# A change to a kernel

A Trainium2 kernel in raw Bass. Each change is traced through the code before it is run; then its result is given, and at the end why.

## The inputs

The reference program's inputs, by name, type and shape:

~~~text
x: float32 [32, 128, 128]
ctx_768: float32 [32, 128, 96]
mask_BxS2_bk0: bool [32, 128]
L0_attn_Wq: float32 [128, 128]
L0_attn_bq: float32 [128]
L0_attn_Wk: float32 [128, 128]
L0_attn_bk: float32 [128]
L0_attn_Wv: float32 [128, 128]
L0_attn_bv: float32 [128]
L0_attn_Wo: float32 [128, 128]
L0_attn_bo: float32 [128]
L0_xattn_Wq: float32 [128, 128]
L0_xattn_bq: float32 [128]
L0_xattn_Wk: float32 [96, 128]
L0_xattn_bk: float32 [128]
L0_xattn_Wv: float32 [96, 128]
L0_xattn_bv: float32 [128]
L0_xattn_Wo: float32 [128, 128]
L0_xattn_bo: float32 [128]
L0_ffn_router_w: float32 [128, 8]
L0_ffn_router_b: float32 [8]
L0_ffn_routed_w1: float32 [8, 128, 64]
L0_ffn_routed_w3: float32 [8, 128, 64]
L0_ffn_routed_w2: float32 [8, 64, 128]
L0_ffn_shared_w1: float32 [2, 128, 64]
L0_ffn_shared_w3: float32 [2, 128, 64]
L0_ffn_shared_w2: float32 [2, 64, 128]
L1_attn_W_attn: float32 [128, 384]
L1_attn_b_attn: float32 [384]
L1_attn_W_proj: float32 [128, 128]
L1_attn_b_proj: float32 [128]
L1_xattn_ln_x_g: float32 [96]
L1_xattn_ln_x_b: float32 [96]
L1_xattn_ln_l_g: float32 [128]
L1_xattn_ln_l_b: float32 [128]
L1_xattn_qn_g: float32 [64]
L1_xattn_kn_g: float32 [64]
L1_xattn_Wq: float32 [128, 128]
L1_xattn_Wkv: float32 [256, 96]
L1_xattn_Wlkv: float32 [256, 128]
L1_xattn_Wo: float32 [128, 128]
L1_xattn_bo: float32 [128]
L1_ffn_router_w: float32 [128, 8]
L1_ffn_router_b: float32 [8]
L1_ffn_w1: float32 [8, 128, 512]
L1_ffn_b1: float32 [8, 512]
L1_ffn_w2: float32 [8, 512, 128]
L1_ffn_b2: float32 [8, 128]
~~~

## The kernel

This version passes the check below. Parts that the changes do not touch are left out, as marked.

~~~python
from contextlib import ExitStack
import math
import numpy as np
import concourse.bass as bass
from concourse import mybir
F32, F32R, U8, I32 = mybir.dt.float32, mybir.dt.float32r, mybir.dt.uint8, mybir.dt.int32
ACT, ALU, AX = mybir.ActivationFunctionType, mybir.AluOpType, mybir.AxisListType
P = 128
B, D, DC = 32, 128, 96
H, DH = 16, 8
GB = 4
NG = B // GB
GT = GB * P
# ... lines 14 to 25 left out
ROW = P + 2
BLANKS = 4
NOWHERE = 1 << 20
AW = ["q", "q2", "k", "k2", "v", "o"]
ATT = {"self": 0, "cross": 1, "causal": 2}
N_WEIGHTS = 3 * len(AW) * P
COL_LATENT = 3 * 4
COL_V0 = COL_LATENT + 6
COL_RELU = COL_V0 + 1
# ... lines 35 to 42 left out
C_ID, C_ONES, C_MASK = 0, P, 5 * P
# ... lines 44 to 62 left out
def phase_semaphores(nc, ctx, phase, kind):
    numbers = sorted(nc.free_semaphores)[-2 * PHASE_SEMS:]
    own, other = (numbers[i * PHASE_SEMS:(i + 1) * PHASE_SEMS] for i in (phase % 2, 1 - phase % 2))
    free = iter(own)
    def sem(name):
        return ctx.enter_context(nc.semaphore(f"{kind}_{name}", num=next(free)))
    return sem, range(other[0], other[-1] + 1)
def batch_columns(tile, it, n):
    return tile[:, bass.ds(it * (8 * P) + n * P, P)]
def load_setup(nc, x, weights, cols, rows, consts, later, sb, sem, ready, routed):
    with ExitStack() as ctx:
        staged = ctx.enter_context(nc.sbuf_tensor("staged_consts", [P, N_CONST_R], F32))
        staged_w = ctx.enter_context(nc.sbuf_tensor("staged_weights", [P, N_WEIGHTS], F32))
        block = ctx.enter_context(nc.Block())
# ... lines 77 to 80 left out
        def _(sp):
            def load_group(sp, G, done):
                sp.dma_start(sb["x"][:, G * GT:(G + 1) * GT].rearrange("p (b d) -> p b d", d=D),
                             x[G * GB:(G + 1) * GB].rearrange("b p d -> p b d")).then_inc(done, 16)
            sp.dma_start(staged[:, :], consts[:, 0:N_CONST_R]).then_inc(consts_in, 16)
            load_group(sp, 0, x_in)
            sp.dma_start(staged_w[:, :], weights).then_inc(weights_in, 16)
            load_group(sp, 1, x_in)
            for G in range(2, NG):
                load_group(sp, G, ready["x"])
            for name, tile, src in later:
                sp.dma_start(sb[tile][:, :], src).then_inc(ready[name], 16)
            sp.wait_ge(blank_made, 2)
            sp.dma_start(routed.rearrange("(p n r) c -> p n (r c)", p=P, r=BLANKS),
                         sb["blank"][:, :, :].rearrange("p r c -> p (r c)").unsqueeze(1)
                         .broadcast_to([P, N_ROUTED // (P * BLANKS), BLANKS * ROW])).then_inc(ready["blank"], 16)
            sp.wait_ge(x_in, 32)
        @block.gpsimd
        def _(pool):
            pool.memset(sb["head_ones"][:, :, :], 0.0).then_inc(ones_zero, 1)
            pool.memset(sb["blank"][:, :, :], 0.0).then_inc(blank_made, 1)
            pool.wait_ge(blank_made, 1)
            pool.memset(sb["blank"][:, :, P].bitcast(I32), NOWHERE).then_inc(blank_made, 1)
            for m in sb["maxes"]:
                pool.memset(m[:, :], 0.0)
            for v in sb["v"]:
                pool.memset(v[:, :, :, :], 0.0)
            pool.wait_ge(ones_zero, 1)
            for j in range(U):
                pool.memset(sb["head_ones"][:, j, DH * j:DH * (j + 1)], 1.0)
        @block.scalar
        def _(act):
            act.dma_start(sb["const"][:, :], consts[:, N_CONST_R:N_CONST]).then_inc(rows_in, 16)
            act.dma_start(sb["cols"][:, :], cols).then_inc(rows_in, 16)
            act.dma_start(sb["rows"][:, :], rows).then_inc(rows_in, 16)
            w_out = weights.rearrange("p (a n c) -> p a n c", n=len(AW), c=P)[:, :, AW.index("o"), :]
            act.dma_start(sb["w_out"][:, :].rearrange("p (a c) -> p a c", c=P), w_out).then_inc(rows_in, 16)
            act.wait_ge(consts_in, 16)
            act.activation(sb["const_r"][:, :], staged[:, :], ACT.Copy)
            act.activation(sb["ident"][:, :], staged[:, C_ID:C_ID + P], ACT.Copy)
        @block.vector
        def _(dve):
# ... lines 123 to 126 left out
            for name in "qk":
# ... lines 128 to 130 left out
                bias, partner_bias = sb["cols"][:, c:c + 1], sb["cols"][:, c + 1:c + 2]
                dve.tensor_tensor(w, w, table(C_TURN, P), ALU.mult).then_inc(turned, 1)
                dve.tensor_tensor(partner, partner, table(C_TURN + P, P), ALU.mult).then_inc(turned, 1)
                dve.tensor_tensor(bias, bias, table(C_TURN_COL, 1), ALU.mult).then_inc(turned, 1)
# ... lines 135 to 138 left out
                dve.tensor_tensor(bias, bias, partner_bias, ALU.add).then_inc(turned, 1)
                made += 2
            dve.wait_ge(turned, made)
            dve.tensor_copy(sb["w_hi"][:, :], staged_w[:, :]).then_inc(split, 1)
            dve.tensor_copy(sb["rows_hi"][:, :], sb["rows"][:, 0:N_ROWS_R]).then_inc(split, 1)
            dve.wait_ge(split, 2)
            dve.tensor_tensor(sb["w_lo"][:, :], staged_w[:, :], sb["w_hi"][:, :].bitcast(F32), ALU.subtract)
            dve.tensor_tensor(sb["rows_lo"][:, :], sb["rows"][:, 0:N_ROWS_R], sb["rows_hi"][:, :].bitcast(F32), ALU.subtract)
ORDERS = {
    "self": {
        "PE": "T s0 f0 m y f1 q^5 s1 k^6 x^7 w k2^6 q2^5 v^4",
        "ACT": "ln^7 m e0 qh^3 xh^7 kh^5 e1",
        "DVE": "m0 a q^5 mo^10 k^6 m1 xl^7 n v^4 k2^6 q2^5",
# ... lines 152 to 160 stand in the diff
        "PE": "s0 k^5 T m y f0 s1 x^6 f1 w q^5 v^4",
        "ACT": "m kh^5 e0 xh^6 e1 k^6 q^5 ln^7 qh^4",
        "DVE": "m0 mo^8 a m1 xl^6 n v^4",
        "POOL": "rs^7 kl^3 q1 q0 km ql^2 bo^4",
    },
    "latent": {
        "PE": "K+2 C^8 T+0 m+0 w-1 f+0 y-2 X^9 s+1 P+5 o-1",
        "ACT": "v+3 sq+3 ax^8 e-1 ac^7 ln^10 oc-2 cp+4 kh+2",
        "DVE": "mc^12 ss+3 M+0 mx^14 d+2 hc^7 hx^8 sp+0 u+3 kl+2 n-1 a-2",
# ... lines 170 to 176 stand in the diff
    def kind(n):
        return kinds[n // B]
    def of_group(G):
        return kinds[G // NG]
    def weight(G, name, rows=P):
        c = (ATT[of_group(G)] * len(AW) + AW.index(name)) * P
        return sb["w_hi"][0:rows, c:c + P], sb["w_lo"][0:rows, c:c + P]
    def bias(G, name):
        c = ATT[of_group(G)] * 4 + AW.index(name)
        return sb["cols"][:, c:c + 1]
    def rows(G, at):
        c = at + ATT[of_group(G)] * P
        return sb["rows"][:, c:c + P]
# ... lines 190 to 196 left out
    def x_group(G, tile="x"):
        return sb[tile][:, G % NG * GT:(G % NG + 1) * GT]
    S, T = bank[:, 0:2 * GT], bank[:, 2 * GT:6 * GT]
    OM, PB = bank[:, 6 * GT:7 * GT], bank[:, 7 * GT:8 * GT]
    def s_bank(u):
        return S[:, (u % 2) * GT:(u % 2 + 1) * GT].rearrange("p (j k) -> p j k", j=U)
    def t_bank(u):
        return T[:, u * GT:(u + 1) * GT]
    AHEAD = {"T": 0, "f0": 0, "f1": 0, "y": -2, "s0": 2, "s1": 2, "m": 1, "w": -1, "e0": 0, "e1": 0, "x0": 0, "x1": 0,
             "m0": 2, "m1": 2, "n": -1, "a": -2, "mc": 1, "q0": 1, "q1": 1, "km2": 2, "km": 3}
    def steps(engine):
        for n in range(-10, NBT + 2):
            found = []
# ... lines 210 to 215 stand in the diff
                        found.append((place / len(order), number, name, first // GB if lead else first))
            for _, _, name, i in sorted(found):
                yield name, i
    def count(engine, names):
        number = {}
        for name, i in steps(engine):
            if name in names:
# ... lines 223 to 229 stand in the diff
    with ExitStack() as ctx:
        def buf(name, shape, dt=F32):
            return ctx.enter_context(nc.sbuf_tensor(f"{kinds[0]}_{name}", shape, dt))
        sem, used_before = phase_semaphores(nc, ctx, phase, kinds[0])
        stats, mean_var = buf("stats", [P, GB, 6]), buf("mean_var", [P, GB, 2])
        var_eps, rstd, power = buf("var_eps", [P, GB]), buf("rstd", [P, GB]), buf("power", [P, GB])
        shift_ln = buf("shift_ln", [P, GB])
        xn = buf("xn", [P, GB, D])
        x_hi, x_lo = buf("x_hi", [P, GT], F32R), buf("x_lo", [P, GT], F32R)
# ... lines 239 to 244 stand in the diff
        full = [buf(f"full{i}", [P, GT]) for i in range(2)]
        kq_hi = [[buf(f"kq_hi{i}{j}", [P, GT], F32R) for j in range(2)] for i in range(2)]
        kq_lo = [[buf(f"kq_lo{i}{j}", [P, GT], F32R) for j in range(2)] for i in range(2)]
# ... lines 248 to 260 left out
        pb_read = sem("pb_read")
        max_done, clipped = sem("max_done"), sem("clipped")
        recip_done, heads_done, x_kept = sem("recip_done"), sem("heads_done"), sem("x_kept")
        power_done, var_done, rstd_made, rstd_done = (sem("power_done"), sem("var_done"), sem("rstd_made"),
                                                      sem("rstd_done"))
# ... lines 266 to 271 stand in the diff
        def rows_of(u):
            return slice(32 * u, 32 * u + 32)
        def batch_cols(n):
            return slice((n % GB) * P, (n % GB + 1) * P)
        def parts_of(G):
            return max(rounded["kh", G], rounded["qh", G]), max(remainders["kl", G], remainders["ql", G])
        @block.tensor
        def _(pe):
            def split_matmul(out, l, r):
                pe.matmul(out, l[0], r[0], start=True, stop=False)
                pe.matmul(out, l[0], r[1], start=False, stop=False)
                return pe.matmul(out, l[1], r[0], start=False, stop=True)
# ... lines 284 to 293 left out
            def scores(n, pair):
                causal = kind(n) == "causal"
# ... lines 296 to 306 left out
            def key_scores(n):
                causal, clip = kind(n) == "causal", kind(n) == "cross"
# ... lines 309 to 349 left out
            def weigh(n):
# ... lines 351 to 353 left out
                pe.wait_ge(neg_max_done, min(n + 3, NBT))
                pe.wait_ge(pb_read, pb_uses["v", n // GB])
# ... lines 356 to 362 left out
            def bank_free(name, i):
                if pb_uses[name, i] > 1:
                    pe.wait_ge(pb_read, pb_uses[name, i] - 1)
# ... lines 366 to 383 left out
            def project(name, G):
                from_context = of_group(G) == "cross" and name != "q"
                bank_free(name, G)
                hi, lo = (c_hi, c_lo) if from_context else (x_hi, x_lo)
                w = weight(G, name, DC if from_context else P)
                if name == "v":
                    for b in range(GB):
                        cols = slice(b * P, (b + 1) * P)
                        mm = split_matmul(PB[:, cols], (hi[:, cols], lo[:, cols]), w)
# ... lines 393 to 400 stand in the diff
                elif step == "y":
                    out_project(i)
                elif step in ("s0", "s1"):
# ... lines 404 to 415 left out
        def _(act):
            def exps(n, pair):
# ... lines 418 to 420 left out
                act.activation(probs[n % 2][:, 2 * pair:2 * pair + 2, :, :].rearrange("p u j q -> p (u j q)"),
                               T[:, 2 * pair * GT:(2 * pair + 2) * GT], ACT.Exp, scale=scale).then_inc(exp_done, 1)
            def copy_neg_max(n):
# ... lines 424 to 426 left out
                act.activation(neg_max[n % 2][:, :], OM, ACT.Copy).then_inc(neg_max_done, 1)
            def full_free(engine, G, i):
                if G > 0:
                    engine.wait_ge(hi_done, rounded[("kh", "qh")[i], G - 1])
                    engine.wait_ge(lo_done, remainders[("kl", "ql")[i], G - 1])
            def evict(name, G):
# ... lines 433 to 435 left out
                act.activation(full[i][:, :], PB, ACT.Identity, bias=bias(G, name)).then_inc(pb_read, 1)
            def hi_of(G, i):
# ... lines 438 to 441 left out
                else:
                    act.wait_ge(pb_read, pb_uses["kq"[i], G])
                act.activation(kq_hi[i][G % 2][:, :], full[i][:, :], ACT.Copy).then_inc(hi_done, 1)
            def layernorm(G):
# ... lines 446 to 448 left out
                for b in range(GB):
                    op = act.activation(xn[:, b, :], x_of(GB * G + b), ACT.Identity,
                                        scale=rstd[:, b:b + 1], bias=shift_ln[:, b:b + 1])
                op.then_inc(xn_done, 1)
            def round_inputs(G):
                act.wait_ge(x_transposed, G + 1)
                act.activation(x_hi[:, :], PB, ACT.Copy).then_inc(x_hi_done, 1)
# ... lines 456 to 463 stand in the diff
                elif step in ("k", "q"):
                    evict(step, i)
                elif step in ("kh", "qh"):
                    hi_of(i, "kq".index(step[0]))
                elif step == "xh":
                    round_inputs(i)
                elif step == "ch":
# ... lines 471 to 474 left out
        def _(dve):
            def head_max(n, pair):
# ... lines 477 to 480 left out
                dve.tensor_reduce(out.rearrange("p j u -> p u j"), S.rearrange("p (u j k) -> p u j k", u=2, j=U),
                                  AX.X, ALU.max, negate=True).then_inc(max_done, 1)
            def clip_scores(n, pair):
                dve.wait_ge(keyed, 2 * (n - B0) + pair + 1)
                t = T[:, 2 * pair * GT:(2 * pair + 2) * GT]
                dve.tensor_scalar(t, t, CLAMP / scale, -CLAMP / scale, ALU.min, ALU.max).then_inc(clipped, 1)
# ... lines 487 to 493 left out
            def rotate(name, G):
# ... lines 495 to 499 left out
                dve.scalar_tensor_tensor(dst[:, :, :], PB.rearrange("p (b t) -> p b t", t=P), bias(G, name),
                                         (sin if second else cos).unsqueeze(1).broadcast_to([P, GB, P]),
                                         ALU.add, ALU.mult).then_inc(pb_read, 1)
            def values(G):
# ... lines 504 to 511 left out
                op.then_inc(pb_read, 1)
            def moments(G):
                if of_group(G) == "self" and G >= 2:
                    dve.wait_ge(x_ready, 16 * (NG - 2))
                if G >= NG:
                    dve.wait_ge(pb_read, pb_uses["y", GB * (G - NG) + GB - 1])
# ... lines 518 to 526 left out
            def input_lo(G):
                dve.wait_ge(x_hi_done, G + 1)
                dve.tensor_tensor(x_lo[:, :], PB, x_hi[:, :].bitcast(F32), ALU.subtract).then_inc(pb_read, 1)
# ... lines 530 to 536 stand in the diff
                dve.wait_ge(lo_done, remainders[("kl", "ql")[i], G])
                c = 2 * (G % NG) + i
                dve.tensor_reduce(sb["lo_sums"][:, c:c + 1], kq_lo[i][G % 2][:, :].bitcast(F32),
                                  AX.X, ALU.add).then_inc(lo_summed, 1)
            def add_output(n):
# ... lines 542 to 549 stand in the diff
                elif step == "n":
                    normalise(i)
                elif step == "a":
# ... lines 553 to 568 left out
        def _(pool):
# ... lines 570 to 582 left out
            def add_bias(G):
                pool.wait_ge(xn_done, G + 1)
                if of_group(G) == "cross":
                    pool.wait_ge(x_kept, 16 * (G - G0 + 1))
                x = x_group(G)
                pool.tensor_tensor(x, x, rows(G, 0).unsqueeze(1).broadcast_to([P, GB, P]), ALU.add).then_inc(biased, 1)
            def turned(G, i):
                last = max(pb_uses["kq"[i], G], pb_uses[("k2", "q2")[i], G])
                pool.wait_ge(pb_read, last)
                if G > 0:
                    pool.wait_ge(hi_done, rounded[("kh", "qh")[i], G - 1])
# ... lines 594 to 596 left out
            def lo_of(G, i):
                pool.wait_ge(hi_done, rounded[("kh", "qh")[i], G])
                if G > 1:
                    pool.wait_ge(shifted, 2 * (GB * G - GB))
                    if of_group(G - 2) == "cross":
                        pool.wait_ge(lo_summed, sums[("ks", "qs")[i], G - 2])
                pool.tensor_tensor(kq_lo[i][G % 2][:, :], full[i][:, :], kq_hi[i][G % 2][:, :].bitcast(F32),
                                   ALU.subtract).then_inc(lo_done, 1)
            def mask(n, out, src, done):
                pool.tensor_tensor(out[n % 2][:, :, :],
                                   src[(n // GB) % 2][:, batch_cols(n)].bitcast(F32).unsqueeze(1).broadcast_to([P, U, P]),
                                   slots.unsqueeze(2).broadcast_to([P, U, P]), ALU.mult).then_inc(done, 1)
# ... lines 609 to 621 left out
            def clip_max(n):
                pool.wait_ge(max_done, 2 * n + 2)
                pool.sem_inc(passed, 1)
# ... lines 625 to 632 stand in the diff
                elif step in ("q0", "q1"):
                    mask_queries(i, int(step[1]))
                elif step in ("kt", "qt"):
                    turned(i, "kq".index(step[0]))
                elif step in ("km2", "km"):
                    mask_keys(i)
                elif step in ("kl", "ql"):
                    lo_of(i, "kq".index(step[0]))
                elif step == "rs":
# ... lines 642 to 647 stand in the diff
                for G in range(NG):
                    if G0:
                        sp.wait_ge(pb_read, pb_uses["y", B0 - B + GB * G + GB - 1])
                    sp.dma_start(x_group(G, "x_before"), x_group(G)).then_inc(x_kept, 16)
                    if G > 0:
# ... lines 653 to 730 stand in the diff
    H1, H3, GATE, YT, TR, LG = ps[0:2], ps[2:4], ps[4], ps[5], ps[6], ps[7]
    cr = sb["const_r"]
    table = lambda c, n: sb["const"][:, c - N_CONST_R:c - N_CONST_R + n]
    first_wins = table(C_DESCEND, E0).unsqueeze(1).broadcast_to([P, GB, E0])
    router_b = sb["rows"][:, R_ROUTER0:R_ROUTER0 + E0]
    WU = 2 * NB * P
    NH = 3
    with ExitStack() as ctx:
        def buf(name, shape, dt=F32):
            return ctx.enter_context(nc.sbuf_tensor(f"ffn0_{name}", shape, dt))
        sem, used_before = phase_semaphores(nc, ctx, phase, "ffn0")
        raw = sb["raw_ffn0"]
        w_hi, w_lo = buf("w_hi", [P, WU + E0], F32R), buf("w_lo", [P, WU + E0], F32R)
# ... lines 744 to 751 left out
        top, first = buf("top", [P, 2, GB]), buf("first", [P, GB])
# ... lines 753 to 765 left out
        y_summed, y_back = sem("y_summed"), sem("y_back")
        x_hi_done, x_lo_done, e_done, g_done = sem("x_hi_done"), sem("x_lo_done"), sem("e_done"), sem("g_done")
        silu_done, gate_copied, y_copied = sem("silu_done"), sem("gate_copied"), sem("y_copied")
# ... lines 769 to 774 stand in the diff
        def run(engine, slot):
            for n in range(-2, 2):
                slot(0, n)
            with engine.Fori(0, 2) as it:
                for n in range(2, 4):
                    slot(it, n)
            for n in range(6, NG + 1):
                slot(0, n)
        def there(it, G):
            return not isinstance(it, int) or 0 <= G < NG
        def columns(it, G, b=0, width=GT):
            return X[:, bass.ds(it * (2 * GT) + G * GT + b * P, width)]
        def hidden_of(n, k):
            return hidden[k % 2] if k < NB - 1 else hidden[2]
        @block.tensor
        def _(pe):
            def split_matmul(out, l, r, start=True, stop=True):
                pe.matmul(out, l[0], r[0], start=start, stop=False)
                pe.matmul(out, l[0], r[1], start=False, stop=False)
                return pe.matmul(out, l[1], r[0], start=False, stop=stop)
            def weight(c, width=P):
                return w_hi[:, c:c + width], w_lo[:, c:c + width]
            def xs(n, cols=slice(0, GT)):
                return x_hi[n % 2][:, cols], x_lo[n % 2][:, cols]
            def up(it, n, k):
# ... lines 800 to 804 left out
                split_matmul(H1[i % 2][:, :], weight(k * P), xs(n)).then_inc(h1_made, 1)
                if i - 1 > 0:
                    pe.wait_ge(product_done, it * (2 * NB) + (i - 1))
                split_matmul(H3[i % 2][:, :], weight((NB + k) * P), xs(n)).then_inc(h3_made, 1)
# ... lines 809 to 854 left out
            def slot(it, n):
                if there(it, n + 1) and not there(it, n):
                    transpose_x(it, n + 1)
                for k in range(NB):
                    if there(it, n):
                        up(it, n, k)
                        if k < NB - 1:
                            spread_gate(it, n, k)
                    if k == 0 and there(it, n) and there(it, n + 1):
                        transpose_x(it, n + 1)
                    if k >= 2 and there(it, n):
                        down(it, n, k - 2)
                    elif k < 2 and there(it, n - 1):
                        down(it, n - 1, NB + k - 2)
                    if k == 1 and there(it, n + 1):
                        make_logits(it, n + 1)
                    if k == 3 and there(it, n - 1):
                        transpose_back(it, n - 1)
                    if k == NB - 1 and there(it, n + 1):
                        transpose_gates(it, n + 1)
# ... lines 875 to 877 left out
        def _(act):
# ... lines 879 to 892 left out
            def normalise(it, G):
# ... lines 894 to 896 left out
                for b in range(GB):
                    op = act.activation(xn[:, b, :], columns(it, G, b, P), ACT.Identity, bias=shift_ln[:, b:b + 1],
                                        scale=rstd[:, b:b + 1])
                op.then_inc(xn_done, 1)
            def slot(it, n):
                for k in range(NB):
                    if k == 0 and not there(it, n) and there(it, n + 1):
                        input_hi(it, n + 1)
                    if there(it, n):
                        make_silu(it, n, k)
                        if k < NB - 1:
                            copy_gate(it, n, k)
                    if k == 0 and there(it, n) and there(it, n + 1):
                        input_hi(it, n + 1)
                    if k == 1 and there(it, n - 1):
                        act.wait_ge(y_summed, it * (2 * NB) + (NB * n))
                        if n - 1 > 0:
                            act.wait_ge(y_back, it * 2 + (n - 1))
                        copy(y[:, :], YT[:, :], y_copied)
                    if k == 3 and there(it, n + 2):
                        normalise(it, n + 2)
                    if k == NB - 1 and there(it, n + 1):
                        act.wait_ge(g_transposed, it * 2 + (n + 2))
                        if n - 1 >= 0:
                            act.wait_ge(gate_spread, it * (2 * NB - 2) + ((NB - 1) * n))
                        copy(g_parts[(n + 1) % 2][:, :], LG[0:2 * E0, :], g_done)
# ... lines 923 to 932 left out
        def _(dve):
# ... lines 934 to 949 left out
            def route(it, n, steps):
                base = RS * n
                for s in steps:
# ... lines 953 to 958 left out
                    if base + s > 0:
                        dve.wait_ge(routed, it * (2 * RS) + (base + s))
# ... lines 961 to 986 left out
                    elif s == 16:
                        op = dve.tensor_tensor(shares[:, :, :, :], one_hot[:, :, :, :],
                                               two[:, :, :].unsqueeze(3).broadcast_to([P, 2, GB, E0]), ALU.mult)
# ... lines 990 to 992 left out
                        op = dve.tensor_copy(gate_parts[:, :, 0:E0], gates[:, :, :])
                    else:
# ... lines 995 to 1001 stand in the diff
                    dve.wait_ge(shift_done, it * 2 + G)
                for b in range(GB):
                    dve.bn_stats(stats[:, b, :], columns(it, G, b, P)).then_inc(stats_done, 1)
# ... lines 1005 to 1014 left out
            def input_lo(it, n):
                dve.wait_ge(x_hi_done, it * 2 + (n + 1))
                dve.tensor_tensor(x_lo[n % 2][:, :], TR[:, :], x_hi[n % 2][:, :].bitcast(F32), ALU.subtract)\
                    .then_inc(x_lo_done, 1)
            def slot(it, n):
                for k in range(NB):
                    if k == 0 and not there(it, n) and there(it, n + 1):
                        input_lo(it, n + 1)
                    if there(it, n):
                        make_product(it, n, k)
# ... lines 1025 to 1030 stand in the diff
                    if k == 2 and there(it, n + 1):
                        route(it, n + 1, range(7, 13))
                    if k == 2 and there(it, n + 2):
                        shift(it, n + 2)
                    if k == 3 and there(it, n + 1):
                        route(it, n + 1, range(13, RS))
                    if k == NB - 1 and there(it, n - 1):
                        dve.wait_ge(y_back, it * 2 + n)
                        dve.wait_ge(xn_done, it * 2 + n)
                        x = columns(it, n - 1)
                        dve.tensor_tensor(x, TR[:, :], x, ALU.add).then_inc(x_added, 1)
            dve.wait_ge(split, 2)
            dve.tensor_tensor(w_lo[:, 0:WU], raw[:, 0:WU], w_hi[:, 0:WU].bitcast(F32), ALU.subtract)
            dve.tensor_tensor(w_lo[:, WU:], raw[:, 3 * NB * P:], w_hi[:, WU:].bitcast(F32), ALU.subtract).then_inc(split_lo, 1)
            run(dve, slot)
        @block.gpsimd
        def _(pool):
# ... lines 1048 to 1067 left out
            def second_exp(it, n):
                pool.wait_ge(routed, it * (2 * RS) + (RS * n + 13))
# ... lines 1070 to 1072 left out
            def slot(it, n):
                for k in range(NB):
                    if k >= 1 and there(it, n):
                        gate_hidden(it, n, k - 1)
                    if k == 1 and there(it, n + 2):
                        reciprocal_deviation(it, n + 2)
                    if k == 2 and there(it, n + 1):
                        second_exp(it, n + 1)
            pool.sem_clear(used_before)
# ... lines 1082 to 1085 left out
def relu_experts(nc, phase, sb, ps, ready, w, routed, returned, out):
    X = sb["x"]
# ... lines 1088 to 1091 left out
    PB = 2 * GB
# ... lines 1093 to 1102 left out
    NX, NY, NW = 8, 4, 4
    with ExitStack() as ctx:
        def buf(name, shape, dt=F32):
            return ctx.enter_context(nc.sbuf_tensor(f"relu_{name}", shape, dt))
        sem, used_before = phase_semaphores(nc, ctx, phase, "relu")
# ... lines 1108 to 1111 left out
        rows = [buf(f"rows{i}", [P, 2, GB, ROW]) for i in range(4)]
        x_t = [buf(f"x_t{i}", [P, GT]) for i in range(2)]
        logits, rest, match = buf("logits", [P, PB, E1]), buf("rest", [P, PB, E1]), buf("match", [P, PB, E1])
        top, first = buf("top", [P, 2, PB]), buf("first", [P, PB])
# ... lines 1116 to 1118 left out
        base, ranked, chosen = buf("base", [P, E1]), buf("ranked", [P, PB, E1]), buf("chosen", [P, 2, PB, E1])
        place = buf("place", [P, 2, PB])
        place_i = [buf(f"place_i{i}", [P, 2, PB], I32) for i in range(2)]
        count, fill = buf("count", [P, E1]), buf("fill", [P, E1, E1])
# ... lines 1123 to 1131 left out
        w_hi = [buf(f"w_hi{i}", [P, F1], F32R) for i in range(2)]
        w_lo = [buf(f"w_lo{i}", [P, F1], F32R) for i in range(2)]
# ... lines 1134 to 1147 left out
        y_summed, y_t_done, y_back, y_done = sem("y_summed"), sem("y_t_done"), sem("y_back"), sem("y_done")
        y_sent = [sem(f"y_sent{i}") for i in range(NY)]
# ... lines 1150 to 1154 left out
        block = ctx.enter_context(nc.Block())
        @block.tensor
        def _(pe):
# ... lines 1158 to 1566 left out
def latent_attention(nc, phase, sb, ps, t, ready):
    kc, HL, DL = DC, 2, D // 2
    X = sb["x"]
    TR, PL, PC, KT, S, T, O, M = ps
    cr, cols = sb["const_r"], sb["cols"]
    ident, ident_r = sb["ident"][:, :], cr[:, C_ID:C_ID + P]
# ... lines 1573 to 1587 left out
    def count(engine, names):
        number = {}
        for name, i in steps(engine):
            if name in names:
                number[name, i] = len(number) + 1
        return number
    m_uses, tr_uses = count("PE", ("m", "o", "y")), count("PE", ("X", "C"))
    rounded, remainders = count("DVE", ("hx", "hc")), count("POOL", ("lx", "lc"))
    with ExitStack() as ctx:
        def buf(name, shape, dt=F32):
            return ctx.enter_context(nc.sbuf_tensor(f"latent_{name}", shape, dt))
        sem, used_before = phase_semaphores(nc, ctx, phase, "latent")
        raw = sb["raw_xattn1"]
        w_hi, w_lo = buf("w_hi", [P, 5 * P], F32R), buf("w_lo", [P, 5 * P], F32R)
        wo = raw[:, 5 * P:6 * P]
# ... lines 1603 to 1646 left out
        block = ctx.enter_context(nc.Block())
# ... lines 1648 to 1656 left out
            def split_matmul(out, l, r, start=True, stop=True):
                pe.matmul(out, l[0], r[0], start=start, stop=False)
                pe.matmul(out, l[0], r[1], start=False, stop=False)
                return pe.matmul(out, l[1], r[0], start=False, stop=stop)
# ... lines 1661 to 1738 left out
            for step, i in steps("PE"):
# ... lines 1740 to 1745 left out
        def _(act):
# ... lines 1747 to 1805 left out
            act.activation(mask_rows[:, :], sb["mask_by_row"][:, :], ACT.Identity, scale=-MASKED,
                           bias=masked[:, :]).then_inc(masks_made, 1)
# ... lines 1808 to 1814 left out
        def _(dve):
# ... lines 1816 to 1894 left out
            def key_lo(n):
# ... lines 1896 to 1908 left out
            for step, i in steps("DVE"):
# ... lines 1910 to 1915 left out
        def _(pool):
# ... lines 1917 to 1960 left out
            def add_bias(G):
                pool.wait_ge(x_normal, G + 1)
                x = X[:, G * GT:(G + 1) * GT]
                pool.tensor_tensor(x, x, bo.unsqueeze(1).broadcast_to([P, GB, P]), ALU.add).then_inc(biased, 1)
            pool.sem_clear(used_before)
# ... lines 1966 to 1978 left out
        def _(sp):
            for G in range(NG):
                if G > 0:
                    sp.wait_ge(c_normal, G)
                sp.dma_start(ctx_in[:, :, :], t["ctx_768"][G * GB:(G + 1) * GB, :, :].rearrange("b p d -> p b d"))\
                    .then_inc(ctx_loaded, 16)
def decoder(nc, t, out):
    with ExitStack() as ctx:
        def buf(name, shape, dt=F32):
            return ctx.enter_context(nc.sbuf_tensor(name, shape, dt))
        def sem(name):
            return ctx.enter_context(nc.semaphore(name))
        sb = {
            "x": buf("x_all", [P, B * D]),
            "const_r": buf("const_r", [P, N_CONST_R], F32R),
            "ident": buf("ident", [P, P]),
            "const": buf("const", [P, N_CONST - N_CONST_R]),
            "cols": buf("cols", [P, N_COLS]),
# ... lines 1997 to 2002 left out
        sb["raw_xattn1"] = buf("raw_xattn1", [P, W_LATENT])
        bank = ctx.enter_context(nc.psum_tensor("bank", [P, 8 * GT], F32))[:, :]
# ... lines 2005 to 2010 stand in the diff
            def buf(name, shape, dt=F32):
                return early.enter_context(nc.sbuf_tensor(name, shape, dt))
            sb.update({
                "w_hi": buf("w_hi", [P, N_WEIGHTS], F32R),
                "w_lo": buf("w_lo", [P, N_WEIGHTS], F32R),
# ... lines 2016 to 2021 left out
            load_setup(nc, t["x"], t["weights"], t["cols"], t["rows"], t["consts"],
                       [("ffn0", "raw_ffn0", t["w_ffn0"]), ("xattn1", "raw_xattn1", t["w_xattn1"]),
                        ("xattn1", "mask_by_row", t["mask_by_row"]), ("xattn1", "mask_by_col", t["mask_by_col"])],
                       sb, sem, ready, routed)
            with ExitStack() as kept:
# ... lines 2027 to 2038 stand in the diff
    c[:, C_ID:C_ID + P] = eye
    for u in range(U):
# ... lines 2041 to 2060 left out
    for n, table in enumerate((hidden.T, hidden)):
        for half in range(2):
            rows = table[half * P // 2:(half + 1) * P // 2]
# ... lines 2064 to 2067 left out
    ch = np.arange(D)
# ... lines 2069 to 2078 left out
def packed(i):
    ch = np.arange(D)
# ... lines 2081 to 2084 left out
    wq, wk, wv, wo = (i["L0_attn_" + n].T for n in ("Wq", "Wk", "Wv", "Wo"))
    bq, bk = i["L0_attn_bq"], i["L0_attn_bk"]
    w = [wq, wq[:, half], wk, wk[:, half], wv, wo]
    cols = [bq, bq[half], bk, bk[half]]
# ... lines 2089 to 2104 left out
    rows = bo + [xa["bo"]] + bv + [i["L0_ffn_router_b"], i["L1_ffn_router_b"]]
# ... lines 2106 to 2109 left out
    w_ffn1 = np.concatenate([i["L1_ffn_w1"], i["L1_ffn_w2"].reshape(E1, C1, P, D).transpose(0, 2, 1, 3).reshape(E1, P, F1)],
# ... lines 2111 to 2140 left out
~~~

## The check

Each version is built for the chip and then run in the instruction-level simulator with its race detector on. The run must end, and the outputs must be finite and agree with the reference within bounds. A version can fail by a data race, a semaphore race, a deadlock, NaN or inf, wrong values, a read of memory that it has not written, or a refusal by the build. The simulator fills memory that was never written with NaN and refuses most reads of bytes that still belong to an earlier tile.

## Change 1, to the kernel above

~~~diff
--- before.py
+++ after.py
@@ -152,9 +152,9 @@
         "POOL": "qt^3 bo^6 rs^8 kl^2 km2 kt^4 q1 ql^2 q0",
     },
     "cross": {
-        "PE": "T s0 k^3 m y x^4 f0 w q^3 f1 s1 c^4 v^3",
-        "ACT": "m xh^4 kh^3 e0 q^3 qh^3 e1 ch^4 ln^5 k^4",
-        "DVE": "cs^3 cl^3 x0 mo^7 a x1 m0 xl^4 n m1 qs^1 ks^2 v^3",
+        "PE": "T s0 k^3 m y x^4 f0 w q^3 f1 s1 c^4 v^3 gv!4 gy!3 gb!2",
+        "ACT": "m xh^4 kh^3 e0 q^3 qh^3 e1 ch^4 ln^5 k^4 gv!4",
+        "DVE": "cs^3 cl^3 x0 mo^7 a x1 m0 xl^4 n m1 qs^1 ks^2 v^3 gk!5 gl!4 gy!3 gz!3 gb!2",
         "POOL": "kl^1 ql^1 mc q1 q0 km bo^2 rs^5",
     },
     "causal": {
@@ -170,7 +170,7 @@
         "POOL": "cn^8 rs^11 ql+1 bo^8 iv+3 lx^7 lc^7",
     },
 }
-def attention(nc, phase, kinds, sb, bank, context=None, x_ready=None):
+def attention(nc, phase, kinds, sb, bank, context=None, x_ready=None, uniform=None):
     NBT, NGT = len(kinds) * B, len(kinds) * NG
     scale = float(DH) ** -0.5
     KEY, QUERY = 0, 1
@@ -210,6 +210,11 @@
             for number, k in enumerate(kinds):
                 order = ORDERS[k][engine].split()
                 for place, step in enumerate(order):
+                    if "!" in step:
+                        name, _, left = step.partition("!")
+                        if n == NBT - int(left):
+                            found.append((place / len(order), number, name, 0))
+                        continue
                     name, _, lead = step.partition("^")
                     first = n + int(lead) if lead else n + AHEAD[name]
                     if first // B == number and not (lead and first % GB):
@@ -223,7 +228,7 @@
                 number[name, i] = len(number) + 1
         return number
     PIECES = ("k", "k2", "q", "q2", "v")
-    pb_uses = count("PE", ("y", "x", "c") + PIECES)
+    pb_uses = count("PE", ("y", "x", "c", "gv", "gy", "gb") + PIECES)
     projections = count("PE", PIECES)
     rounded, remainders = count("ACT", ("kh", "qh")), count("POOL", ("kl", "ql"))
     turns, sums = count("POOL", ("kt", "qt")), count("DVE", ("ks", "qs"))
@@ -239,6 +244,11 @@
         if "cross" in kinds:
             ctx_in = buf("ctx_in", [P, GB, DC])
             c_hi, c_lo = buf("c_hi", [DC, GT], F32R), buf("c_lo", [DC, GT], F32R)
+            key_hi, key_lo = buf("key_hi", [DC, B], F32R), buf("key_lo", [DC, B], F32R)
+            v_mean, v_hi, v_lo = buf("v_mean", [P, B]), buf("v_hi", [P, B], F32R), buf("v_lo", [P, B], F32R)
+            zeros, bad, found = buf("zeros", [P, 2 * NG]), buf("bad", [P, 1]), buf("found", [P, 1])
+            ones, y_mean = buf("ones", [P, P]), buf("y_mean", [B, D])
+            y_rows = [buf(f"y_rows{i}", [P, GT]) for i in range(2)]
         if "self" in kinds:
             by_cos = [buf(f"by_cos{i}", [P, GB, P]) for i in range(2)]
             by_sin = [buf(f"by_sin{i}", [P, GB, P]) for i in range(2)]
@@ -266,6 +276,12 @@
         full_done, lo_done, k_masked, q_masked = sem("full_done"), sem("lo_done"), sem("k_masked"), sem("q_masked")
         max_clipped, biased, lo_summed = sem("max_clipped"), sem("biased"), sem("lo_summed")
         ctx_loaded = sem("ctx_loaded")
+        keys_summed, keys_split, mean_made, mean_split = (sem("keys_summed"), sem("keys_split"), sem("mean_made"),
+                                                          sem("mean_split"))
+        y_made, y_kept, y_sent, y_back, kept_done = (sem("y_made"), sem("y_kept"), sem("y_sent"), sem("y_back"),
+                                                     sem("kept_done"))
+        ones_set, bad_summed, bad_spread, found_done = (sem("ones_set"), sem("bad_summed"), sem("bad_spread"),
+                                                        sem("found_done"))
         block = ctx.enter_context(nc.Block())
         B0 = kinds.index("cross") * B if "cross" in kinds else NBT
         G0 = B0 // GB
@@ -393,8 +409,23 @@
                 else:
                     mm = split_matmul(PB, w, (hi[:, :], lo[:, :]))
                 mm.then_inc(projected, 1)
+            def mean_of_values():
+                pe.wait_ge(keys_split, 2)
+                bank_free("gv", 0)
+                split_matmul(PB[:, 0:B], weight(NGT - 1, "v", DC), (key_hi[:, :], key_lo[:, :])).then_inc(mean_made, 1)
+            def mean_output():
+                pe.wait_ge(mean_split, 3)
+                bank_free("gy", 0)
+                split_matmul(PB[0:B, 0:D], (v_hi[:, :], v_lo[:, :]), weight(NGT - 1, "o")).then_inc(y_made, 1)
+            def spread_bad():
+                pe.wait_ge(bad_summed, 2)
+                pe.wait_ge(ones_set, 1)
+                bank_free("gb", 0)
+                pe.matmul(PB[:, 0:1], ones[:, :], bad[:, :], start=True, stop=True).then_inc(bad_spread, 1)
             for step, i in steps("PE"):
-                if step == "T":
+                if step[0] == "g":
+                    {"gv": mean_of_values, "gy": mean_output, "gb": spread_bad}[step]()
+                elif step == "T":
                     key_scores(i)
                 elif step in ("f0", "f1"):
                     shift(i, int(step[1]))
@@ -456,8 +487,16 @@
             def round_context(G):
                 act.wait_ge(c_transposed, G - G0 + 1)
                 act.activation(c_hi[:, :], PB[0:DC, :], ACT.Copy).then_inc(c_hi_done, 1)
+            def keep_mean():
+                act.wait_ge(mean_made, 1)
+                act.activation(v_mean[:, :], PB[:, 0:B], ACT.Identity, scale=1.0 / P,
+                               bias=sb["cols"][:, COL_V0:COL_V0 + 1]).then_inc(pb_read, 1)
+                act.wait_ge(pb_read, pb_uses["gv", 0])
+                act.activation(v_hi[:, :], v_mean[:, :], ACT.Copy).then_inc(mean_split, 2)
             for step, i in steps("ACT"):
-                if step in ("e0", "e1"):
+                if step == "gv":
+                    keep_mean()
+                elif step in ("e0", "e1"):
                     exps(i, int(step[1]))
                 elif step == "m":
                     copy_neg_max(i)
@@ -530,7 +569,7 @@
             def context_sums(G):
                 dve.wait_ge(c_hi_done, G - G0 + 1)
                 dve.tensor_reduce(sb["key_sums"][:, G % NG * GB:(G % NG + 1) * GB],
-                                  PB[0:DC, :].rearrange("p (b k) -> p b k", k=P), AX.X, ALU.add)
+                                  PB[0:DC, :].rearrange("p (b k) -> p b k", k=P), AX.X, ALU.add).then_inc(keys_summed, 1)
             def context_lo(G):
                 dve.tensor_tensor(c_lo[:, :], PB[0:DC, :], c_hi[:, :].bitcast(F32), ALU.subtract).then_inc(pb_read, 1)
             def sum_lo(G, i):
@@ -542,8 +581,32 @@
                 dve.wait_ge(out_projected, n + 1)
                 dve.wait_ge(biased, n // GB + 1)
                 dve.tensor_tensor(x_of(n), PB[:, 0:P], x_of(n), ALU.add).then_inc(pb_read, 1)
+            def split_keys():
+                dve.wait_ge(keys_summed, NG)
+                dve.tensor_copy(key_hi[:, :], sb["key_sums"][:, :]).then_inc(keys_split, 1)
+                dve.wait_ge(keys_split, 1)
+                dve.tensor_tensor(key_lo[:, :], sb["key_sums"][:, :], key_hi[:, :].bitcast(F32), ALU.subtract)\
+                    .then_inc(keys_split, 1)
+            def mean_lo():
+                dve.wait_ge(mean_split, 2)
+                dve.tensor_tensor(v_lo[:, :], v_mean[:, :], v_hi[:, :].bitcast(F32), ALU.subtract).then_inc(mean_split, 1)
+            def keep_output():
+                dve.wait_ge(y_made, 1)
+                dve.tensor_tensor(y_mean[:, :], PB[0:B, 0:D], rows(NGT - 1, 0)[0:B, :], ALU.add).then_inc(pb_read, 1)
+            def find_bad():
+                dve.wait_ge(lo_summed, 2 * NG)
+                dve.tensor_scalar(zeros[:, :], sb["lo_sums"][:, :], 0.0, None, ALU.mult).then_inc(bad_summed, 1)
+                dve.wait_ge(bad_summed, 1)
+                dve.tensor_reduce(bad[:, :], zeros[:, :], AX.X, ALU.add).then_inc(bad_summed, 1)
+            def set_flag():
+                dve.wait_ge(bad_spread, 1)
+                dve.tensor_copy(found[:, :], PB[:, 0:1]).then_inc(pb_read, 1)
+                dve.wait_ge(pb_read, pb_uses["gb", 0])
+                dve.tensor_tensor(sb["flag"][:, :], found[:, :], found[:, :], ALU.not_equal)
             for step, i in steps("DVE"):
-                if step in ("x0", "x1"):
+                if step[0] == "g":
+                    {"gk": split_keys, "gl": mean_lo, "gy": keep_output, "gz": find_bad, "gb": set_flag}[step]()
+                elif step in ("x0", "x1"):
                     clip_scores(i, int(step[1]))
                 elif step in ("m0", "m1"):
                     head_max(i, int(step[1]))
@@ -625,8 +688,15 @@
                 m = maxes[n % 2][:, :].rearrange("p (j s) -> p j s", s=P + 1)[:, :, 0:P:32]
                 pool.tensor_scalar(m, m, CLAMP / scale, -CLAMP / scale, ALU.min, ALU.max).then_inc(max_clipped, 1)
             pool.sem_clear(used_before)
+            def add_mean(G):
+                pool.wait_ge(y_back, 16 * (G + 1))
+                pool.wait_ge(x_kept, 16 * NG)
+                x = sb["x_before"][:, G * GT:(G + 1) * GT]
+                pool.tensor_tensor(x, x, y_rows[G % 2][:, :], ALU.add).then_inc(kept_done, 1)
             pool.memset(power[:, :], -0.5).then_inc(power_done, 1)
             pool.wait_ge(power_done, 1)
+            if "cross" in kinds:
+                pool.memset(ones[:, :], 1.0).then_inc(ones_set, 1)
             for step, i in steps("POOL"):
                 if step == "mc":
                     clip_max(i)
@@ -642,6 +712,9 @@
                     reciprocal_deviation(i)
                 elif step == "bo":
                     add_bias(i)
+            if "cross" in kinds:
+                for G in range(NG):
+                    add_mean(G)
         if "cross" in kinds:
             @block.sync
             def _(sp):
@@ -653,78 +726,14 @@
                         sp.wait_ge(c_transposed, G)
                     sp.dma_start(ctx_in[:, :, :], context[G * GB:(G + 1) * GB, :, :].rearrange("b p d -> p b d"))\
                         .then_inc(ctx_loaded, 16)
-def uniform_guard(nc, phase, sb, ps):
-    a = ATT["cross"]
-    wv, wo = (slice((a * len(AW) + AW.index(n)) * P, (a * len(AW) + AW.index(n) + 1) * P) for n in "vo")
-    with ExitStack() as ctx:
-        def buf(name, shape, dt=F32):
-            return ctx.enter_context(nc.sbuf_tensor(f"guard_{name}", shape, dt))
-        sem, used_before = phase_semaphores(nc, ctx, phase, "guard")
-        key_hi, key_lo = buf("key_hi", [DC, B], F32R), buf("key_lo", [DC, B], F32R)
-        zeros, bad, ones, flag = buf("zeros", [P, 2 * NG]), buf("bad", [P, 1]), buf("ones", [P, P]), ps[0][:, 256:257].bitcast(I32)
-        found = buf("found", [P, 1])
-        v_mean, v_hi, v_lo = buf("v_mean", [P, B]), buf("v_hi", [P, B], F32R), buf("v_lo", [P, B], F32R)
-        y = buf("y", [B, D])
-        steps, ones_set, means_made, mean_copied = sem("steps"), sem("ones_set"), sem("means_made"), sem("mean_copied")
-        y_made, y_spread, y_added = sem("y_made"), sem("y_spread"), sem("y_added")
-        block = ctx.enter_context(nc.Block())
-        @block.gpsimd
-        def _(pool):
-            pool.sem_clear(used_before)
-            pool.memset(ones[:, :], 1.0).then_inc(ones_set, 1)
-        @block.vector
-        def _(dve):
-            dve.tensor_copy(key_hi[:, :], sb["key_sums"][:, :]).then_inc(steps, 1)
-            dve.tensor_scalar(zeros[:, :], sb["lo_sums"][:, :], 0.0, None, ALU.mult).then_inc(steps, 1)
-            dve.wait_ge(steps, 2)
-            dve.tensor_tensor(key_lo[:, :], sb["key_sums"][:, :], key_hi[:, :].bitcast(F32), ALU.subtract)\
-                .then_inc(steps, 1)
-            dve.tensor_reduce(bad[:, :], zeros[:, :], AX.X, ALU.add).then_inc(steps, 1)
-            dve.wait_ge(means_made, 1)
-            dve.tensor_copy(found[:, :], ps[1][:, 0:1]).then_inc(steps, 1)
-            dve.wait_ge(mean_copied, 2)
-            dve.tensor_tensor(v_lo[:, :], v_mean[:, :], v_hi[:, :].bitcast(F32), ALU.subtract).then_inc(steps, 1)
-            dve.wait_ge(steps, 6)
-            dve.tensor_tensor(flag[:, :], found[:, :], found[:, :], ALU.not_equal).then_inc(steps, 1)
-            dve.wait_ge(y_made, 1)
-            dve.tensor_tensor(y[:, :], ps[2][0:B, 0:D], sb["rows"][0:B, a * P:(a + 1) * P], ALU.add)\
-                .then_inc(steps, 1)
-            for g in range(NG):
-                dve.wait_ge(y_spread, g + 1)
-                cols = slice(g * GT, (g + 1) * GT)
-                dve.tensor_tensor(sb["x_before"][:, cols], ps[1 + g % 7][:, :], sb["x_before"][:, cols], ALU.add)\
-                    .then_inc(y_added, 1)
-            dve.wait_ge(steps, 8)
-            dve.wait_ge(y_added, NG)
-            dve.copy_predicated(sb["x"][:, :], flag.broadcast_to([P, B * D]), sb["x_before"][:, :])
-        @block.tensor
-        def _(pe):
-            def split_matmul(out, l, r):
-                pe.matmul(out, l[0], r[0], start=True, stop=False)
-                pe.matmul(out, l[0], r[1], start=False, stop=False)
-                return pe.matmul(out, l[1], r[0], start=False, stop=True)
-            pe.wait_ge(ones_set, 1)
-            pe.wait_ge(steps, 4)
-            split_matmul(ps[0][:, 0:B], (sb["w_hi"][0:DC, wv], sb["w_lo"][0:DC, wv]), (key_hi[:, :], key_lo[:, :]))
-            pe.matmul(ps[1][:, 0:1], ones[:, :], bad[:, :], start=True, stop=True).then_inc(means_made, 1)
-            pe.wait_ge(steps, 6)
-            split_matmul(ps[2][0:B, 0:D], (v_hi[:, :], v_lo[:, :]), (sb["w_hi"][:, wo], sb["w_lo"][:, wo]))\
-                .then_inc(y_made, 1)
-            pe.wait_ge(steps, 8)
-            for b in range(B):
-                if b == 7 * GB:
-                    pe.wait_ge(y_added, 1)
-                mm = pe.matmul(ps[1 + (b // GB) % 7][:, (b % GB) * P:(b % GB + 1) * P],
-                               sb["ident"][0:B, b:b + 1].broadcast_to([B, P]), y[:, :], start=True, stop=True)
-                if b % GB == GB - 1:
-                    mm.then_inc(y_spread, 1)
-        @block.scalar
-        def _(act):
-            act.wait_ge(means_made, 1)
-            act.activation(v_mean[:, :], ps[0][:, 0:B], ACT.Identity, scale=1.0 / P,
-                           bias=sb["cols"][:, COL_V0:COL_V0 + 1]).then_inc(mean_copied, 1)
-            act.wait_ge(mean_copied, 1)
-            act.activation(v_hi[:, :], v_mean[:, :], ACT.Copy).then_inc(mean_copied, 1)
+                sp.wait_ge(pb_read, pb_uses["gy", 0])
+                sp.dma_start(uniform, y_mean[:, :]).then_inc(y_sent, 16)
+                sp.wait_ge(y_sent, 16)
+                for G in range(NG):
+                    if G > 1:
+                        sp.wait_ge(kept_done, G - 1)
+                    sp.dma_start(y_rows[G % 2][:, :], uniform[G * GB:(G + 1) * GB, :].rearrange("b d -> (b d)").unsqueeze(0)
+                                 .broadcast_to([P, GT])).then_inc(y_back, 16)
 def gated_experts(nc, phase, sb, ps, ready):
     NB = E0 // 2 + 1
     X = sb["x"]
@@ -769,6 +778,7 @@
         stats_done, mean_done, shift_done, xn_done = sem("stats_done"), sem("mean_done"), sem("shift_done"), sem("xn_done")
         routed, x_added = sem("routed"), sem("x_added")
         product_done, gated, shared_done = sem("product_done"), sem("gated"), sem("shared_done")
+        chosen = sem("chosen")
         constants, var_done, rstd_done, passed = sem("constants"), sem("var_done"), sem("rstd_done"), sem("passed")
         RS = 20
         block = ctx.enter_context(nc.Block())
@@ -995,7 +1005,11 @@
                         op = dve.tensor_tensor(gate_parts[:, :, E0:2 * E0], gates[:, :, :],
                                                gate_parts[:, :, 0:E0].bitcast(F32), ALU.subtract)
                     op.then_inc(routed, 1)
+            def choose(it, G):
+                dve.copy_predicated(columns(it, G), sb["flag"][:, :].broadcast_to([P, GT]),
+                                    sb["x_before"][:, bass.ds(it * (2 * GT) + G * GT, GT)]).then_inc(chosen, 1)
             def moments(it, G):
+                dve.wait_ge(chosen, it * 2 + (G + 1))
                 if G > 0:
                     dve.wait_ge(mean_done, it * (2 * GB) + (GB * G))
                     dve.wait_ge(rstd_done, it * 2 + G)
@@ -1025,6 +1039,7 @@
                     if k == 0 and there(it, n) and there(it, n + 1):
                         input_lo(it, n + 1)
                     if k == 0 and there(it, n + 2):
+                        choose(it, n + 2)
                         moments(it, n + 2)
                     if k == 1 and there(it, n + 1):
                         route(it, n + 1, range(0, 7))
@@ -2005,6 +2020,7 @@
         ps = [bank[:, i * GT:(i + 1) * GT] for i in range(8)]
         ready = {name: sem(f"{name}_weights_in") for name in ("x", "blank", "ffn0", "xattn1")}
         routed = nc.dram_tensor("routed", (N_ROUTED, ROW), F32, kind="Internal").ap()
+        uniform = nc.dram_tensor("uniform", (B, D), F32, kind="Internal").ap()
         returned = nc.dram_tensor("returned", (2 * B * P, D), F32, kind="Internal").ap()
         sb["blank"] = buf("blank", [P, BLANKS, ROW])
         with ExitStack() as early:
@@ -2027,12 +2043,12 @@
                 sb["x_before"] = kept.enter_context(nc.sbuf_tensor("x_before", [P, B * D], F32))
                 sb["key_sums"] = kept.enter_context(nc.sbuf_tensor("key_sums", [DC, B], F32))
                 sb["lo_sums"] = kept.enter_context(nc.sbuf_tensor("lo_sums", [P, 2 * NG], F32))
-                attention(nc, 0, ("self", "cross"), sb, bank, t["ctx_768"], ready["x"])
-                uniform_guard(nc, 1, sb, ps)
-            gated_experts(nc, 2, sb, ps, ready)
-            attention(nc, 3, ("causal",), sb, bank)
-        latent_attention(nc, 4, sb, ps, t, ready)
-        relu_experts(nc, 5, sb, ps, ready, t["w_ffn1"], routed, returned, out)
+                sb["flag"] = kept.enter_context(nc.sbuf_tensor("flag", [P, 1], I32))
+                attention(nc, 0, ("self", "cross"), sb, bank, t["ctx_768"], ready["x"], uniform)
+                gated_experts(nc, 1, sb, ps, ready)
+            attention(nc, 2, ("causal",), sb, bank)
+        latent_attention(nc, 3, sb, ps, t, ready)
+        relu_experts(nc, 4, sb, ps, ready, t["w_ffn1"], routed, returned, out)
 def shape_constants():
     c = np.zeros((P, N_CONST), np.float32)
     eye = np.eye(P, dtype=np.float32)
~~~

### Trace

1. Hunks in order.
   - `ORDERS["cross"]`: PE gains `gv!4 gy!3 gb!2`, ACT gains `gv!4`, DVE gains five g-steps. POOL is unchanged.
   - `attention` gains `uniform`. `steps` gains the `!` branch. `pb_uses` counts gv, gy and gb.
   - New cross buffers (key_hi/lo, v_mean/hi/lo, zeros, bad, found, ones, y_mean, y_rows) and 13 semaphores.
   - PE: three functions writing PB (bank 7). ACT: `keep_mean`. DVE: `keys_summed` increment and five functions. POOL: `ones` memset and `add_mean`. SP: round trip through DRAM `uniform`.
   - `uniform_guard` is removed. `gated_experts` gains `choose` and `chosen`.
   - `decoder`: `uniform`, `sb["flag"]`, `x_before` kept through `gated_experts`, phases renumbered.

2. Placement of the g-steps. For `("self","cross")`, NBT = 64 and NGT = 16. `if n == NBT - int(left)` puts gk at n=59, gv and gl at 60, gy and gz at 61, gb at 62. The last `cs^3` is G=15 at n=57, the last `ks^2` at 58, and the last `qs^1` at 59. So `keys_summed` reaches 8 before gk and `lo_summed` reaches 16 before gz. The chain gk → gv → keep_mean → gl → gy → keep_output runs forward through n=59, 60, 61.

3. Can PB uses tangle at the end? PE does y58 then gv at n=60, y59 then gy at 61, y60 then gb at 62. DVE `a` has the same -2 lead: a59 precedes `keep_output`, and a60 precedes `set_flag`. Each next PB user waits through `bank_free` or its own wait for the previous `pb_read`, so `act.wait_ge(pb_read, pb_uses["gv", 0])` can be met only after the v_mean write. That question closes with `bank_free("gy", 0)` and its sisters.

4. Shapes. gv: lhsT [96,128], rhs [96,32], output [128,32]. gy: lhsT [128,32], rhs [128,128], output [32,128] at `PB[0:B, 0:D]`. gb: output [128,1]. `weight(NGT - 1, ...)` resolves to kinds[1], cross; `rows(NGT - 1, 0)` starts at column 128, the removed `a * P`. All are legal. `then_inc(mean_split, 2)` raises a compute semaphore by two in one step, whereas the Trainium skill's overview speaks of increments by 1 for compute; whether the builder objects is not shown.

5. SP round trip. `y_sent` reaches 16 before the read of `uniform`. `y_rows[G % 2]` is reused after `kept_done >= G - 1`. `y_back` is shared by two DMAs in flight (G=0 and 1), while POOL waits for 16 first. The Trainium skill's DMA page warns that such a prefix wait can pass early. The older `x_kept` does the same thing for its first two transfers, so how the simulator treats it is open. This is a possible fault, late in the phase.

6. `choose`: runs at n+2 for G=0..3, then in the loop 4,5 and 6,7. The wait value it*2+(G+1) gives 1..8, one increment each. `moments` waits `chosen` before `bn_stats`, so X is ordered. `flag` and `x_before` are written in phase 0, and a later block reads them. Phase parities still alternate 0..4. PHASE_SEMS and the SBUF total are in unseen lines.

7. The sort key is `place / len(order)`. Adding g-steps changes `len(order)` for every n, not only the last ones. PE goes 13 → 16, ACT 10 → 11, DVE 13 → 18, while the self orders keep 14, 7 and 11. Where self and cross steps share an n, does their interleaving change?

8. PB order on PE around the transition. At n=28: self y26 at 4/14=.286, cross x at 5/16=.3125 (was .385), c at .6875. At n=29: k at .125, y27 at .286, q at .5, v at .75. The PB order is the same before and after.

9. DVE at n=28: xl8 moves from 7/13=.538 to 7/18=.389, now before self m1(30) at 5/11=.455. xl8 needs ACT xh8 and PE x8. PE x8 sits at .3125, before self s1(30) at .5, so PE gets there without m1(30). No block arises there.

10. ACT at n=28. The cross order is m0 xh1 kh2 e0 3 q4 qh5 e1 6 ch7 ln8 k9 gv10. `k^4` gives first=32, 32//32=1 and 32%4=0, so evict of k for G=8 falls at n=28. Its key was 9/10=.9 and is now 9/11=.818. Self `e1` has lead 0, first=28, key 6/7=.857. Before the change: e1(28), then k8. After it: k8, then e1(28). The pair has swapped.

11. Who produces k8? PE cross `k^3` gives first=32 at n=29, key 2/16=.125. Ahead of it at n=29 stand self T(29) at key 0 and s0(31) at .071. So PE must pass T(29) to project k8.

12. What does T(29) need? `T = bank[:, 2 * GT:6 * GT]` is one set of four banks. `exps` reads `T[:, 2 * pair * GT:(2 * pair + 2) * GT]`, so e1(28) reads the upper two banks of batch 28. `key_scores(29)` refills these banks, with no second copy, so it must be held until e1(28) has increased `exp_done`. That wait is in left-out lines, but without it the passing version would overwrite scores before their exponentials.

13. The cycle: ACT stands in `evict("k", 8)` until PE projects k8 (its wait is also left out, but it reads PB that the projection fills). PE stands in T(29) until e1(28). e1(28) is queued on ACT behind the evict. The Trainium skill's PSUM page calls ScalarE's queue strict FIFO, so e1(28) cannot overtake. Program order is fixed on PE too, so no schedule escapes.

14. Ranking: the cycle at n=28/29 lies midway through phase 0, before any g-step, the `y_back` wait or `choose`. It is certain given the single T, whereas the `y_back` and increment-by-two doubts are only possible. A refusal over semaphores or space would come earlier, but nothing printed shows one. The forecast is a deadlock between ACT and PE.

Verdict before the run: it deadlocks (chance of passing: 6 in 100).

### Result

The version deadlocked.

~~~text
DeadlockException: Deadlock detected!
simulate(): machine quiescent with 29 timeline(s) still parked — deadlock:
  core 0 I-2488: parked on SemWait { wait: SyncWait { sync_type: semaphore, id: 149, ant_name: Some("self_exp_done"), wait_mode: sem_ge_imm, wait_value: Some(58), wait_reg: None }, receive_overhead_ns: 29 }
  core 0 I-5733: parked on SemWait { wait: SyncWait { sync_type: semaphore, id: 138, ant_name: Some("self_projected"), wait_mode: sem_ge_imm, wait_value: Some(41), wait_reg: None }, receive_overhead_ns: 4 }
  core 0 I-6876: parked on SemWait { wait: SyncWait { sync_type: semaphore, id: 139, ant_name: Some("self_scored"), wait_mode: sem_ge_imm, wait_value: Some(63), wait_reg: None }, receive_overhead_ns: 11 }
  core 0 I-8169: parked on SemWait { wait: SyncWait { sync_type: semaphore, id: 148, ant_name: Some("self_hi_done"), wait_mode: sem_ge_imm, wait_value: Some(18), wait_reg: None }, receive_overhead_ns: 8 }
  core 0 I-8754: parked on SemWait 
~~~

## Trying a fix

Steps 10 to 13 found it. `self_exp_done` 58 is T(29)'s need, 2 * 29; `self_projected` 41 is k for G=8, after 8 * 5 self projections. The unnamed engines are likely PE and ACT. The divisor `len(order)` must again exclude the `!` steps. The message is cut at I-8754.

~~~diff
--- before.py
+++ after.py
@@ -210,14 +210,15 @@
             for number, k in enumerate(kinds):
                 order = ORDERS[k][engine].split()
+                length = sum("!" not in step for step in order)
                 for place, step in enumerate(order):
                     if "!" in step:
                         name, _, left = step.partition("!")
                         if n == NBT - int(left):
-                            found.append((place / len(order), number, name, 0))
+                            found.append((place / length, number, name, 0))
                         continue
                     name, _, lead = step.partition("^")
                     first = n + int(lead) if lead else n + AHEAD[name]
                     if first // B == number and not (lead and first % GB):
-                        found.append((place / len(order), number, name, first // GB if lead else first))
+                        found.append((place / length, number, name, first // GB if lead else first))
             for _, _, name, i in sorted(found):
                 yield name, i
~~~

All older steps regain the keys of the passing version, so e1(28) again precedes k for G=8. The g-steps stand last in each list and get keys of at least 1; gk to gb still run forward through n=59 to 62. No buffer or semaphore is added. The remaining risk is a fault that the deadlock hid: `y_back` is shared by two transfers in flight, as `x_kept` already is, and `choose` has not yet run. Chance of passing: 83 in 100.

The patched version failed with a semaphore race.

~~~text
SemaphoreRace: Pool (I-8719) waits for semaphore $179 self_y_back >= 16, which can be met by SP (I-8778) (incremented it to 16) and also by SP (I-8779) (incremented it to 32): on hardware the wait may pass after either.
~~~

### A second try, on top of the first

The deadlock no longer shows; the fault it hid is the one that step 5 held possible. `add_mean(0)` on Pool waits for `y_back` 16. SP sends transfers 0 and 1 with no wait between them, since `if G > 1` first holds G=2. I-8778 raises the count to 16 and I-8779 to 32. The increment of transfer 1 is ordered neither after Pool's wait nor after the increment of transfer 0, so shares of both transfers can add up to 16 while part of `y_rows[0]` is missing. For G >= 2, `kept_done` of G - 1 still leaves transfer G - 1 unordered with transfer G. Each transfer must follow its predecessor's completion. A wait on SP before each `dma_start` supplies that with no new semaphore. `x_kept` stands unedited: the passing version has it.

~~~diff
--- before.py
+++ after.py
@@ -732,4 +732,6 @@
                 sp.wait_ge(y_sent, 16)
                 for G in range(NG):
+                    if G > 0:
+                        sp.wait_ge(y_back, 16 * G)
                     if G > 1:
                         sp.wait_ge(kept_done, G - 1)
~~~

Before transfer G, SP now waits until `y_back` has all 16 * G counts, so every later increment follows those that Pool's wait for 16 * (G + 1) counts, and no early share can fill in. SP waits only for its own finished transfers and for `add_mean` of earlier groups, so no cycle arises. No buffer or semaphore is added. What remains is `choose` in the next phase and its loop arithmetic; its counts run from 1 to 8 as they should. Chance of passing: 85 in 100.

The patched version passed the check.

The run confirms both patches together; the first was shown alone to remove the deadlock, and no chip ran the patched version. The `y_back` race is cured, but with more order than needed: transfers 0 and 1 fill different buffers of `y_rows` and could overlap with one semaphore per buffer. That overlap is given up. The second try's sentence that each transfer must follow its predecessor's completion is thus too strict: with one semaphore per buffer, `kept_done` already orders each reuse of a buffer after the wait that Pool made for it. By the printed lines `x_kept` looks alike: `add_bias(8)` waits for 16, and no printed wait orders the second transfer after that wait or after the first transfer's increments. The check accepts it all the same.

## Why change 1 failed

Two rules decide the runs. Program order on each engine, merged by sort key, must not put a wait ahead of the step that it depends on. Before the change the divisor counted only ordinary steps: self `e1` at 6/7 stood before cross `k^4` at 9/10, and that narrow gap alone protected the pair. A chip would hang too, by the queue order that step 13 names (not run).

A wait for at least a count is safe if each increment that it does not count comes after the wait, or after the increments that it does count. For `add_mean(0)` neither held. On a chip the partial counts of the two transfers could likewise fill the wait early (not run). Before the change `attention` had no `y_back`: `uniform_guard` spread the rows by matmuls, with no trip through DRAM.

The trace in hindsight. The forecast of a deadlock was right, for the right cause. Step 10 decided it, with steps 11 to 13 closing the cycle. Steps 12 and 13 rested on waits in left-out lines; the printed waits on `self_exp_done` and `self_projected` fit both.

Step 4's doubt about `then_inc(mean_split, 2)` raised no refusal: the patched version keeps it and passed. Space and semaphores sufficed likewise.

Step 5's `y_back` doubt was real. The deadlock hid it in the first run, and it failed the check as soon as the order was restored. Step 14 ranked it as only possible. That `x_kept` passes was no proof for `y_back`; why the check accepts the one and refuses the other is not shown.

To carry over. When steps are added to an order whose sort key divides by the list's length, recompute the keys of all existing steps and look for swapped pairs against the other lists merged with it, then check each swapped pair for a wait that the other engine can meet only later. Then look past the first fault: where two transfers in flight share one semaphore, check that a wait for the first cannot be met by counts of the second.
